# A change to a kernel

A Trainium2 kernel in raw Bass. Each change is traced through the code before it is run; then its result is given, and at the end why.

## The inputs

From the reference program:

~~~python
kernel_name = 'mk_adj_resnorm_d1_adj_r2_7d141e'
_drawn_inputs = setup_inputs
def setup_inputs(seed: int=0):
    np.random.seed(seed)
    _w = jnp.asarray
    def _rec_inputs():
        import jax
        import jax.numpy as jnp
        _gk = jax.random.key(seed)
        x = -0.0001538 + 1 * jax.random.normal(jax.random.fold_in(_gk, 1), (128, 128, 384), jnp.float32)
        _a = jax.random.bernoulli(jax.random.fold_in(_gk, 2), 0.125, (128, 128, 128))
        _a = jnp.logical_or(_a, jnp.swapaxes(_a, -1, -2))
        _a = jnp.logical_or(_a, jnp.eye(128, dtype=bool))
        adj = _a
        return (x, adj)
    x, adj = _rec_inputs()
    def _L0_gnn_setup():
        import jax, jax.numpy as jnp
        import numpy as np
        B, S, H = (4, 1024, 384)
        NUM_HEADS = 6
        HEAD_SIZE = H // NUM_HEADS
        NEG = -9000000000000000.0
        def _heads(x):
            b, s, _ = x.shape
            return x.reshape(b, s, NUM_HEADS, HEAD_SIZE).transpose(0, 2, 1, 3)
        key = jax.random.key(seed)
        ks = jax.random.split(key, 10)
        seq_inputs = jax.random.normal(ks[0], (B, S, H), dtype=jnp.float32)
        gm = jax.random.randint(ks[1], (B, S, S), 0, 2) > 0
        graph_mask = gm | jnp.eye(S, dtype=bool)[None]
        sc = 1.0 / np.sqrt(H)
        Wq = jax.random.normal(ks[2], (H, H), dtype=jnp.float32) * sc
        bq = jnp.zeros((H,), dtype=jnp.float32)
        Wk = jax.random.normal(ks[3], (H, H), dtype=jnp.float32) * sc
        bk = jnp.zeros((H,), dtype=jnp.float32)
        Wv = jax.random.normal(ks[4], (H, H), dtype=jnp.float32) * sc
        bv = jnp.zeros((H,), dtype=jnp.float32)
        Wf = jax.random.normal(ks[5], (H, H), dtype=jnp.float32) * sc
        bf = jnp.zeros((H,), dtype=jnp.float32)
        return {'seq_inputs': seq_inputs, 'Wq': Wq, 'bq': bq, 'Wk': Wk, 'bk': bk, 'Wv': Wv, 'bv': bv, 'Wf': Wf, 'bf': bf, 'graph_mask': graph_mask}
    _L0_gnn_all = _L0_gnn_setup()
    _L0_gnn_in = {k: v for k, v in _L0_gnn_all.items() if k in ('Wq', 'bq', 'Wk', 'bk', 'Wv', 'bv', 'Wf', 'bf')}
    del _L0_gnn_all
    return {'x': x, 'adj': adj, 'L0_gnn_Wq': _L0_gnn_in['Wq'], 'L0_gnn_bq': _L0_gnn_in['bq'], 'L0_gnn_Wk': _L0_gnn_in['Wk'], 'L0_gnn_bk': _L0_gnn_in['bk'], 'L0_gnn_Wv': _L0_gnn_in['Wv'], 'L0_gnn_bv': _L0_gnn_in['bv'], 'L0_gnn_Wf': _L0_gnn_in['Wf'], 'L0_gnn_bf': _L0_gnn_in['bf']}
def setup_inputs(seed=0):
    import zlib
    import numpy as np
    out = dict(_drawn_inputs(seed))
    spreads = {'L0_gnn_bq': (0.0, 0.337),
     'L0_gnn_bk': (0.0, 0.8),
     'L0_gnn_bv': (0.0, 0.1),
     'L0_gnn_bf': (0.0, 0.1)}
    factors = {}
    for name, (base, spread) in spreads.items():
        noise = np.random.default_rng([zlib.crc32(name.encode()), seed]).standard_normal(out[name].shape)
        drawn = base * np.exp(spread * noise) if base else spread * noise
        out[name] = jnp.asarray(drawn.astype(out[name].dtype))
    for name, factor in factors.items():
        out[name] = (out[name] * factor).astype(out[name].dtype)
    return out
~~~

## The kernel

This version passes the check below.

~~~python
from contextlib import ExitStack
import concourse.bass as bass
from concourse import mybir
F32 = mybir.dt.float32
F32R = mybir.dt.float32r
U8 = mybir.dt.uint8
ALU = mybir.AluOpType
ACT = mybir.ActivationFunctionType
GRAPHS, TOK, HID = 128, 128, 384
HEAD = 64
HEADS = HID // HEAD
CH = HID // 128
GROUP = 2
QUADS, SIDE = 4, 32
LOAD = 4
RING = 4
V_RING = 6
PT_RING = 3
BF_RING = 5
NEG = -9000000000000000.0
EPS = 1e-05
FLOAT_MAX = 3.4028234663852886e38
FIRST, TAIL = -8, GRAPHS - 2
QK_CHUNKS = ((("q", 0), ("k", 0), ("q", 1)), (("k", 1), ("q", 2), ("k", 2)))
class Slot:
    def __init__(self, n):
        self.n, self.j = n, n % RING
    def at(self, d):
        return self.n + d
    def turn(self, d, ring, by=16):
        return by * ((self.n + d) // ring) + by
    def has(self, d):
        return 0 <= self.n + d < GRAPHS
    def after(self, d):
        return self.n >= d
    def qk(self):
        return -2 <= self.n < GRAPHS - 2
    def before(self):
        return Slot(self.n - 1)
    def half(self, d):
        return (self.j + d) % 2
    def parity(self, d):
        return (self.j + d) % 4 // 2
SLOTS = tuple(Slot(n) for n in range(FIRST, TAIL))
FLIPS = (slice(0, 512), slice(512, 768))
def at(g, d):
    return Slot(g + d)
def build(nc, x, adj, Wq, bq, Wk, bk, Wv, bv, Wf, bf, out):
    with ExitStack() as ctx:
        def sb(name, shape, dt=F32):
            return ctx.enter_context(nc.sbuf_tensor(name, shape, dt))
        def ps(name, shape):
            return ctx.enter_context(nc.psum_tensor(name, shape, F32))
        def sem(name):
            return ctx.enter_context(nc.semaphore(name))
        stages = {w: sb(f"stage_{w}", [128, CH, HID]) for w in "qkvf"}
        stage = {w: stages[w][:] for w in "qkvf"}
        w_hi = {w: sb(f"w{w}_hi", [128, CH, HID], F32R) for w in "qkvf"}
        w_lo = {w: sb(f"w{w}_lo", [128, CH, HID], F32R) for w in "qkvf"}
        b_col = {w: sb(f"b{w}_col", [128, CH]) for w in "qkv"}
        bf_row = sb("bf_row", [128, HID])
        out_bias = sb("out_bias", [128, HID])
        bv_rows = sb("bv_rows", [128, CH, 128])
        minus_half = sb("minus_half", [128, 1])
        ident = sb("ident", [128, 128])
        x_in = sb("x_in", [TOK, RING, HID])
        x_quad = sb("x_quad", [128, 2, LOAD * QUADS, CH * SIDE])
        xt = sb("xt", [128, 2, CH * TOK])
        x_bf = sb("x_bf", [TOK, BF_RING, HID])
        adj_in = sb("adj_in", [TOK, RING, TOK], U8)
        edge_bias = sb("edge_bias", [TOK, 2, TOK])
        xt_hi = sb("xt_hi", [128, 2, CH, GROUP * TOK], F32R)
        xt_lo = sb("xt_lo", [128, 2, CH, GROUP * TOK], F32R)
        q_hi = sb("q_hi", [128, 2, CH, GROUP * TOK], F32R)
        q_lo = sb("q_lo", [128, 2, CH, GROUP * TOK], F32R)
        k_hi = sb("k_hi", [128, 2, CH, GROUP, 2 * TOK], F32R)
        k_lo = sb("k_lo", [128, 2, CH, GROUP, 2 * TOK], F32R)
        v_hi = sb("v_hi", [TOK, V_RING, HID], F32R)
        v_lo = sb("v_lo", [TOK, V_RING, HID], F32R)
        neg_scores = sb("neg_scores", [TOK, HEADS * TOK])
        neg_max = sb("neg_max", [TOK, 2, HEADS])
        probs = sb("probs", [TOK, 2, HEADS * TOK])
        prob_sum = sb("prob_sum", [TOK, 2, HEADS])
        prob_inv = sb("prob_inv", [TOK, 2, HEADS])
        turned = sb("turned", [TOK, 2, QUADS, HEADS * SIDE])
        pt = sb("pt", [TOK, PT_RING, QUADS * HEADS * SIDE])
        pt_hi = sb("pt_hi", [TOK, 2, HEADS * TOK], F32R)
        pt_lo = sb("pt_lo", [TOK, 2, HEADS * TOK], F32R)
        ctx_hi = sb("ctx_hi", [128, CH, TOK], F32R)
        ctx_lo = sb("ctx_lo", [128, CH, TOK], F32R)
        resid = sb("resid", [TOK, 2, HID])
        stats = sb("stats", [TOK, 6])
        mean_var = sb("mean_var", [TOK, 2, 2])
        var_eps = sb("var_eps", [TOK, 2])
        rstd = sb("rstd", [TOK, 2])
        shift = sb("shift", [TOK, 2])
        normed = sb("normed", [TOK, 2, HID])
        moved = nc.dram_tensor("moved", (2, TOK, QUADS, HEADS * SIDE), F32, kind="Internal").ap()
        sc_ps = ps("sc_ps", [TOK, 1024])
        pc_ps = ps("pc_ps", [128, 1024])
        ac_ps = ps("ac_ps", [128, 1024])
        b_ps = ps("b_ps", [128, 512])
        a_ps, c_ps = ac_ps[:, 0:512], ac_ps[:, 512:1024]
        o_ps = ps("o_ps", [TOK, 512])
        qk_ps = (a_ps, b_ps, c_ps)
        pcs = (pc_ps, ac_ps)
        ctx_his, ctx_los = (ctx_hi, q_hi[:, 0, :, 0:TOK]), (ctx_lo, q_lo[:, 0, :, 0:TOK])
        w_loaded = {w: sem(f"w{w}_loaded") for w in "qkvf"}
        cols_loaded, bf_loaded = sem("cols_loaded"), sem("bf_loaded")
        consts_made, keys_zeroed = sem("consts_made"), sem("keys_zeroed")
        ident_zeroed, ident_made = sem("ident_zeroed"), sem("ident_made")
        q_scaled, bq_scaled = sem("q_scaled"), sem("bq_scaled")
        ones_made, bv_repeated, bv_projected = sem("ones_made"), sem("bv_repeated"), sem("bv_projected")
        out_bias_made = sem("out_bias_made")
        w_hi_made, w_lo_made = sem("w_hi_made"), sem("w_lo_made")
        x_loaded = [sem(f"x_loaded{j}") for j in range(RING)]
        quads_loaded = [sem(f"quads_loaded{j}") for j in range(2)]
        adj_loaded = [sem(f"adj_loaded{j}") for j in range(RING)]
        stored = [sem(f"stored{j}") for j in range(2)]
        blocks_out = [sem(f"blocks_out{j}") for j in range(2)]
        pt_loaded = [sem(f"pt_loaded{j}") for j in range(PT_RING)]
        scores_done = [sem(f"scores_done{i}") for i in range(2)]
        qk_done = [sem(f"qk_done{c}") for c in range(CH)]
        ctx_done, proj_done, v_done = sem("ctx_done"), sem("proj_done"), sem("v_done")
        probs_flipped = sem("probs_flipped")
        exp_done = [sem(f"exp_done{p}") for p in range(CH)]
        pt_hi_done, pt_hi_here = sem("pt_hi_done"), sem("pt_hi_here")
        qk_hi_done = [sem(f"qk_hi_done{c}") for c in range(CH)]
        ctx_hi_done, xt_hi_done, v_hi_done = sem("ctx_hi_done"), sem("xt_hi_done"), sem("v_hi_done")
        normed_done = sem("normed_done")
        masked = [sem(f"masked{p}") for p in range(CH)]
        qk_lo_done = [sem(f"qk_lo_done{c}") for c in range(CH)]
        xt_done, turned_done = sem("xt_done"), sem("turned_done")
        ctx_lo_done, v_lo_done = sem("ctx_lo_done"), sem("v_lo_done")
        inv_done, resid_done, stats_done = sem("inv_done"), sem("resid_done"), sem("stats_done")
        mean_done = sem("mean_done")
        edges_done, x_bf_done, probs_done = sem("edges_done"), sem("x_bf_done"), sem("probs_done")
        xt_lo_done, pt_lo_done, pt_lo_here = sem("xt_lo_done"), sem("pt_lo_done"), sem("pt_lo_here")
        eps_added, rstd_made, shift_made = sem("eps_added"), sem("rstd_made"), sem("shift_made")
        block = ctx.enter_context(nc.Block())
        @block.sync
        def _(sp):
            def load_weight(w, W):
                for quad in range(QUADS):
                    part, rows = slice(SIDE * quad, SIDE * (quad + 1)), slice(96 * quad, 96 * (quad + 1))
                    sp.dma_start(stage[w][part], W[rows].rearrange("(c j) n -> j c n", j=SIDE)).then_inc(w_loaded[w], 16)
            def load_quad(group, quad):
                four = x[LOAD * group:LOAD * (group + 1)].rearrange("g (f i) c -> i (g f) c", i=SIDE)
                sp.dma_start(x_quad[SIDE * quad:SIDE * (quad + 1), group % 2],
                             four[:, :, 96 * quad:96 * (quad + 1)]).then_inc(quads_loaded[group % 2], 16)
            def load_quads(group):
                for quad in range(QUADS):
                    load_quad(group, quad)
            load_weight("q", Wq)
            load_quads(0)
            load_weight("k", Wk)
            load_weight("v", Wv)
            sp.dma_start(stage["f"], Wf.rearrange("(c p) n -> p c n", p=128)).then_inc(w_loaded["f"], 64)
            load_quads(1)
            def load_x(s):
                jx = (s.j + 2) % RING
                if s.after(2):
                    sp.wait_ge(x_bf_done, s.at(-1))
                sp.dma_start(x_in[:, jx, :], x[s.at(2)]).then_inc(x_loaded[jx], 16)
            def load_edges(s):
                if s.after(0):
                    sp.wait_ge(edges_done, s.at(1))
                sp.dma_start(adj_in[:, s.j, :], adj[s.at(4)]).then_inc(adj_loaded[s.j], 16)
            def store(s):
                sp.wait_ge(normed_done, s.at(-5))
                sp.dma_start(out[s.at(-6)], normed[:, s.half(0), :]).then_inc(stored[s.half(0)], 16)
            def move_blocks(s):
                r, to, old = s.half(1), s.at(-1) % PT_RING, s.at(-3) % PT_RING
                sp.wait_ge(turned_done, s.at(0))
                if s.after(3):
                    sp.wait_ge(pt_loaded[old], s.turn(-3, PT_RING, 64))
                sp.dma_start(moved[r], turned[:, r]).then_inc(blocks_out[r], 16)
                sp.wait_ge(blocks_out[r], s.turn(-1, 2))
                if s.after(4):
                    sp.wait_ge(pt_lo_done, s.at(-3))
                for b in range(QUADS):
                    sp.dma_start(pt[SIDE * b:SIDE * (b + 1), to, :].rearrange("i (a n) -> i a n", a=QUADS),
                                 moved[r, :, b, :].rearrange("(a i) n -> i a n", i=SIDE)).then_inc(pt_loaded[to], 16)
            def slot(s):
                if s.has(2):
                    load_x(s)
                if s.has(4):
                    load_edges(s)
                if s.has(-6):
                    store(s)
                if s.has(-1):
                    move_blocks(s)
                group, place = divmod(s.n + 9, LOAD)
                if place == 0 and 2 <= group < GRAPHS // LOAD:
                    sp.wait_ge(xt_done, LOAD * (group - 1))
                    load_quads(group)
            for s in SLOTS:
                slot(s)
            move_blocks(at(125, 1))
            for g in range(TAIL - 6, GRAPHS):
                store(at(g, 6))
            for j in range(2):
                sp.wait_ge(stored[j], 16 * GRAPHS // 2)
        @block.gpsimd
        def _(pool):
            nc.gpsimd.memset(ident[:], 0.0).then_inc(ident_zeroed, 1)
            pool.wait_ge(ident_zeroed, 1)
            nc.gpsimd.affine_select(out=ident[:], in_=ident[:], compare_op=ALU.not_equal, fill=1.0, base=0,
                                    pattern=[[-1, 128]], channel_multiplier=1).then_inc(ident_made, 1)
            nc.gpsimd.memset(minus_half[:], -0.5).then_inc(consts_made, 1)
            pool.wait_ge(consts_made, 1)
            def edges(s):
                ja = (s.j + 1) % RING
                pool.wait_ge(adj_loaded[ja], s.turn(1, RING))
                if s.after(1):
                    pool.wait_ge(masked[CH - 1], s.at(0))
                nc.gpsimd.tensor_scalar(edge_bias[:, s.half(1), :], adj_in[:, ja, :], -1.0, -NEG,
                                        ALU.add, ALU.mult).then_inc(edges_done, 1)
            def xt_low(s):
                cols = slice(s.half(0) * TOK, (s.half(0) + 1) * TOK)
                pool.wait_ge(xt_hi_done, s.at(5))
                nc.gpsimd.tensor_tensor(xt_lo[:, s.parity(0), :, cols],
                                        xt[:, s.half(0), :].rearrange("p (c t) -> p c t", c=CH),
                                        xt_hi[:, s.parity(0), :, cols].bitcast(F32),
                                        ALU.subtract).then_inc(xt_lo_done, 1)
            def x_and_bias(s):
                pool.wait_ge(x_loaded[s.j], s.turn(0, RING))
                if s.n == 0:
                    pool.wait_ge(out_bias_made, 1)
                if s.after(BF_RING):
                    pool.wait_ge(resid_done, s.at(1 - BF_RING))
                nc.gpsimd.tensor_tensor(x_bf[:, s.n % BF_RING, :], x_in[:, s.j, :], out_bias[:], ALU.add).then_inc(x_bf_done, 1)
            def pt_low(s):
                r, at = s.half(0), s.at(-2) % PT_RING
                pool.wait_ge(pt_hi_done, s.at(-1))
                nc.gpsimd.tensor_tensor(pt_lo[:, r, :].rearrange("k (h a j) -> k h a j", h=HEADS, a=QUADS),
                                        pt[:, at, :].rearrange("k (a h j) -> k h a j", h=HEADS, a=QUADS),
                                        pt_hi[:, r, :].bitcast(F32).rearrange("k (h a j) -> k h a j", h=HEADS, a=QUADS),
                                        ALU.subtract).then_inc(pt_lo_done, 1)
            def spread(s):
                h = s.half(0)
                pool.wait_ge(mean_done, s.at(-3))
                nc.gpsimd.tensor_scalar(var_eps[:, h:h + 1], mean_var[:, h, 1:2], EPS, None,
                                        ALU.add).then_inc(eps_added, 1)
                pool.wait_ge(eps_added, s.at(-3))
                nc.gpsimd.tensor_tensor(rstd[:, h:h + 1], var_eps[:, h:h + 1], minus_half[:],
                                        ALU.pow).then_inc(rstd_made, 1)
                pool.wait_ge(rstd_made, s.at(-3))
                nc.gpsimd.tensor_scalar(shift[:, h:h + 1], mean_var[:, h, 0:1], rstd[:, h:h + 1], -1.0,
                                        ALU.mult, ALU.mult).then_inc(shift_made, 1)
            def normalised(s):
                pool.wait_ge(inv_done, s.at(1))
                p = probs[:, s.half(0), :].rearrange("q (h k) -> q h k", h=HEADS)
                r = prob_inv[:, s.half(0), :].unsqueeze(2).to_broadcast([TOK, HEADS, TOK])
                nc.gpsimd.tensor_tensor(p, p, r, ALU.mult).then_inc(probs_done, 1)
            def slot(s):
                if s.has(1):
                    edges(s)
                if s.has(4):
                    xt_low(s)
                if s.has(0):
                    x_and_bias(s)
                if s.before().has(-2):
                    pt_low(s.before())
                if s.before().has(-4):
                    spread(s.before())
                if s.has(0):
                    normalised(s)
            for s in SLOTS:
                slot(s)
            edges(at(127, -1))
            pt_low(at(123, 2))
            x_and_bias(at(126, 0))
            pt_low(at(124, 2))
            normalised(at(126, 0))
            spread(at(121, 4))
            pt_low(at(125, 2))
            normalised(at(127, 0))
            spread(at(122, 4))
            spread(at(123, 4))
            x_and_bias(at(127, 0))
            for g in range(124, GRAPHS):
                spread(at(g, 4))
        @block.scalar
        def _(act):
            for w, b in (("q", bq), ("k", bk), ("v", bv)):
                act.dma_start(b_col[w][:], b.rearrange("(c p) -> p c", p=128),
                              allow_slow_non_contiguous=True).then_inc(cols_loaded, 16)
            act.dma_start(bf_row[:], bf.rearrange("(a n) -> a n", a=1).partition_broadcast(128)).then_inc(bf_loaded, 16)
            def weight_high(w):
                if w == "q":
                    act.wait_ge(q_scaled, 1)
                else:
                    act.wait_ge(w_loaded[w], 64)
                nc.scalar.copy(w_hi[w][:], stage[w]).then_inc(w_hi_made, 1)
            def xt_high(s):
                act.wait_ge(xt_done, s.at(5))
                nc.scalar.copy(xt_hi[:, s.parity(0), :, s.half(0) * TOK:(s.half(0) + 1) * TOK],
                               xt[:, s.half(0), :].rearrange("p (c t) -> p c t", c=CH)).then_inc(xt_hi_done, 1)
            def pt_high(s):
                r, at = s.half(0), s.at(-2) % PT_RING
                act.wait_ge(pt_loaded[at], s.turn(-2, PT_RING, 64))
                nc.scalar.copy(pt_hi[:, r, :].rearrange("k (h a j) -> k h a j", h=HEADS, a=QUADS),
                               pt[:, at, :].rearrange("k (a h j) -> k h a j", h=HEADS, a=QUADS)).then_inc(pt_hi_done, 1)
            def exps(s, p):
                act.wait_ge(masked[p], s.at(1))
                for h in (2 * p, 2 * p + 1):
                    cols = slice(h * TOK, (h + 1) * TOK)
                    last = nc.scalar.activation(probs[:, s.half(0), cols], neg_scores[:, cols], ACT.Exp, scale=-1.0,
                                                bias=neg_max[:, s.half(0), h:h + 1],
                                                accum_out=prob_sum[:, s.half(0), h:h + 1])
                last.then_inc(exp_done[p], 1)
            def qk_high(s, i):
                par, (w, c) = s.parity(2), QK_CHUNKS[s.j % 2][i]
                src = qk_ps[i][:, 0:GROUP * TOK]
                if s.n == -2:
                    act.wait_ge(cols_loaded, 48)
                    act.wait_ge(bq_scaled, 1)
                act.wait_ge(qk_done[i], s.at(3))
                if w == "q":
                    nc.scalar.activation(q_hi[:, par, c, :], src, ACT.Identity,
                                         bias=b_col["q"][:, c:c + 1]).then_inc(qk_hi_done[i], 1)
                else:
                    for h in range(2):
                        rows = slice(HEAD * h, HEAD * (h + 1))
                        last = nc.scalar.activation(
                            k_hi[rows, par, c, :, h * TOK:(h + 1) * TOK],
                            src[rows, :].rearrange("p (g t) -> p g t", g=GROUP), ACT.Identity,
                            bias=b_col["k"][rows, c:c + 1])
                    last.then_inc(qk_hi_done[i], 1)
            def ctx_high(s, place=0):
                act.wait_ge(ctx_done, s.at(-2))
                pc3 = pcs[place][:, 0:CH * 256].rearrange("p (c n) -> p c n", c=CH)
                for h in range(2):
                    rows = slice(HEAD * h, HEAD * (h + 1))
                    last = nc.scalar.copy(ctx_his[place][rows], pc3[rows, :, h * TOK:(h + 1) * TOK])
                last.then_inc(ctx_hi_done, 1)
            def v_high(s):
                act.wait_ge(v_done, s.at(2))
                nc.scalar.copy(v_hi[:, s.at(1) % V_RING, :], b_ps[:, 0:HID]).then_inc(v_hi_done, 1)
            def norm(s):
                h = s.half(0)
                act.wait_ge(shift_made, s.at(-3))
                if s.after(6):
                    act.wait_ge(stored[h], s.turn(-6, 2))
                nc.scalar.activation(normed[:, h, :], resid[:, h, :], ACT.Identity, scale=rstd[:, h:h + 1],
                                     bias=shift[:, h:h + 1]).then_inc(normed_done, 1)
            def slot(s):
                if s.has(4):
                    xt_high(s)
                if s.before().has(-2):
                    pt_high(s.before())
                if s.has(0):
                    exps(s, 0)
                if s.qk():
                    qk_high(s, 1)
                    qk_high(s, 0)
                if s.before().has(-3):
                    ctx_high(s.before())
                if s.qk():
                    qk_high(s, 2)
                if s.has(0):
                    exps(s, 1)
                if s.has(1):
                    v_high(s)
                if s.has(0):
                    exps(s, 2)
                if s.before().has(-4):
                    norm(s.before())
            weight_high("q")
            weight_high("k")
            for s in SLOTS:
                if s.n == -2:
                    weight_high("v")
                    weight_high("f")
                slot(s)
            def pt_high_here(g):
                for i, cols in enumerate(FLIPS):
                    act.wait_ge(probs_flipped, 2 * (g - TAIL) + i + 1)
                    nc.scalar.copy(pt_hi[:, g % 2, cols], sc_ps[:, cols]).then_inc(pt_hi_here, 1)
            pt_high(at(123, 2))
            exps(at(126, 0), 0)
            exps(at(126, 0), 1)
            ctx_high(at(122, 3))
            exps(at(126, 0), 2)
            pt_high(at(124, 2))
            exps(at(127, 0), 0)
            ctx_high(at(123, 3), 1)
            exps(at(127, 0), 1)
            exps(at(127, 0), 2)
            pt_high(at(125, 2))
            ctx_high(at(124, 3), 0)
            v_high(at(127, -1))
            norm(at(121, 4))
            pt_high_here(126)
            norm(at(122, 4))
            ctx_high(at(125, 3), 1)
            pt_high_here(127)
            norm(at(123, 4))
            ctx_high(at(126, 3), 0)
            norm(at(124, 4))
            ctx_high(at(127, 3), 1)
            for g in range(125, GRAPHS):
                norm(at(g, 4))
        @block.vector
        def _(dve):
            k_zero = [t[rows, :, :, :, cols] for t in (k_hi, k_lo)
                      for rows, cols in ((slice(0, 64), slice(TOK, 2 * TOK)), (slice(64, 128), slice(0, TOK)))]
            for t in k_zero:
                for par in range(2):
                    last = nc.vector.memset(t[:, par].rearrange("p c g k -> p (c g) k").bitcast(F32), 0.0)
            last.then_inc(keys_zeroed, 1)
            nc.vector.memset(bv_rows[:], 1.0).then_inc(ones_made, 1)
            dve.wait_ge(cols_loaded, 48)
            nc.vector.tensor_scalar(b_col["q"][:], b_col["q"][:], 0.125, None, ALU.mult).then_inc(bq_scaled, 1)
            dve.wait_ge(ones_made, 1)
            for c in range(CH):
                nc.vector.tensor_scalar(bv_rows[:, c, :], bv_rows[:, c, :], b_col["v"][:, c:c + 1], None,
                                        ALU.mult).then_inc(bv_repeated, 1)
            dve.wait_ge(w_loaded["q"], 64)
            nc.vector.tensor_scalar(stage["q"], stage["q"], 0.125, None, ALU.mult).then_inc(q_scaled, 1)
            def weight_low(i, w):
                dve.wait_ge(w_hi_made, i + 1)
                nc.vector.tensor_tensor(w_lo[w][:], stage[w], w_hi[w][:].bitcast(F32),
                                        ALU.subtract).then_inc(w_lo_made, 1)
            def residual(s):
                dve.wait_ge(proj_done, s.at(-3))
                if s.n > TAIL:
                    dve.wait_ge(normed_done, s.at(-5))
                nc.vector.tensor_tensor(resid[:, s.half(0), :], o_ps[:, 0:HID], x_bf[:, s.at(-4) % BF_RING, :],
                                        ALU.add).then_inc(resid_done, 1)
            def x_turned(s):
                four, g = divmod(s.n + 5, LOAD)
                dve.wait_ge(quads_loaded[four % 2], 64 * (four // 2) + 64)
                if s.after(-3):
                    dve.wait_ge(xt_lo_done, s.at(4))
                nc.vector.transpose(xt[:, s.half(1), :], x_quad[:, four % 2, QUADS * g:QUADS * (g + 1), :].rearrange(
                    "p f (c j) -> p c f j", c=CH)).then_inc(xt_done, 1)
            def masked_max(s, p):
                if p == 0:
                    dve.wait_ge(edges_done, s.at(1))
                if p != 1:
                    dve.wait_ge(scores_done[p // 2], s.at(1))
                if s.n == GRAPHS - 1:
                    dve.wait_ge(exp_done[p], s.at(0))
                for h in (2 * p, 2 * p + 1):
                    cols = slice(h * TOK, (h + 1) * TOK)
                    last = nc.vector.tensor_tensor_reduce(
                        out=neg_scores[:, cols], in0=sc_ps[:, cols], in1=edge_bias[:, s.half(0), :], scale=-1.0,
                        scalar=FLOAT_MAX, op0=ALU.add, op1=ALU.min,
                        accum_out=neg_max[:, s.half(0), h:h + 1])
                last.then_inc(masked[p], 1)
            def probs_turned(s):
                r = s.half(1)
                dve.wait_ge(probs_done, s.at(0))
                if s.after(3):
                    dve.wait_ge(blocks_out[r], s.turn(-3, 2))
                nc.vector.transpose(turned[:, r], probs[:, r, :].rearrange(
                    "q (h b j) -> q b h j", h=HEADS, b=QUADS)).then_inc(turned_done, 1)
            def statistics(s):
                dve.wait_ge(resid_done, s.at(-3))
                nc.vector.bn_stats(stats[:], resid[:, s.half(0), :]).then_inc(stats_done, 1)
            def mean_and_var(s):
                dve.wait_ge(stats_done, s.at(-3))
                nc.vector.bn_aggr(mean_var[:, s.half(0), :], stats[:]).then_inc(mean_done, 1)
            def qk_low(s, i):
                par, (w, c) = s.parity(2), QK_CHUNKS[s.j % 2][i]
                src = qk_ps[i][:, 0:GROUP * TOK]
                dve.wait_ge(qk_hi_done[i], s.at(3))
                if w == "q":
                    nc.vector.scalar_tensor_tensor(out=q_lo[:, par, c, :], in0=src, scalar=b_col["q"][:, c:c + 1],
                                                   in1=q_hi[:, par, c, :].bitcast(F32), op0=ALU.add,
                                                   op1=ALU.subtract).then_inc(qk_lo_done[i], 1)
                else:
                    for h in range(2):
                        rows, cols = slice(HEAD * h, HEAD * (h + 1)), slice(h * TOK, (h + 1) * TOK)
                        last = nc.vector.scalar_tensor_tensor(
                            out=k_lo[rows, par, c, :, cols], in0=src[rows, :].rearrange("p (g t) -> p g t", g=GROUP),
                            scalar=b_col["k"][rows, c:c + 1], in1=k_hi[rows, par, c, :, cols].bitcast(F32),
                            op0=ALU.add, op1=ALU.subtract)
                    last.then_inc(qk_lo_done[i], 1)
            def ctx_low(s, place=0):
                dve.wait_ge(ctx_hi_done, s.at(-2))
                pc3 = pcs[place][:, 0:CH * 256].rearrange("p (c n) -> p c n", c=CH)
                for h in range(2):
                    rows = slice(HEAD * h, HEAD * (h + 1))
                    last = nc.vector.tensor_tensor(ctx_los[place][rows], pc3[rows, :, h * TOK:(h + 1) * TOK],
                                                   ctx_his[place][rows].bitcast(F32), ALU.subtract)
                last.then_inc(ctx_lo_done, 1)
            def v_low(s):
                r = s.at(1) % V_RING
                dve.wait_ge(v_hi_done, s.at(2))
                nc.vector.tensor_tensor(v_lo[:, r, :], b_ps[:, 0:HID], v_hi[:, r, :].bitcast(F32),
                                        ALU.subtract).then_inc(v_lo_done, 1)
            def inverse_sums(s):
                dve.wait_ge(exp_done[CH - 1], s.at(1))
                nc.vector.reciprocal(prob_inv[:, s.half(0), :], prob_sum[:, s.half(0), :]).then_inc(inv_done, 1)
            def slot(s):
                if s.before().has(-4):
                    residual(s.before())
                if s.has(5):
                    x_turned(s)
                if s.has(0):
                    masked_max(s, 0)
                    masked_max(s, 1)
                if s.has(-1):
                    probs_turned(s)
                if s.before().has(-4):
                    statistics(s.before())
                if s.qk():
                    qk_low(s, 1)
                if s.before().has(-4):
                    mean_and_var(s.before())
                if s.qk():
                    qk_low(s, 0)
                if s.before().has(-3):
                    ctx_low(s.before())
                if s.has(0):
                    masked_max(s, 2)
                if s.qk():
                    qk_low(s, 2)
                if s.has(1):
                    v_low(s)
                if s.has(0):
                    inverse_sums(s)
            for s in SLOTS:
                if s.n == -3:
                    weight_low(0, "q")
                    weight_low(1, "k")
                if s.n == -2:
                    weight_low(2, "v")
                if s.n == 0:
                    dve.wait_ge(bf_loaded, 16)
                    dve.wait_ge(bv_projected, 1)
                    nc.vector.tensor_tensor(out_bias[:], o_ps[:, 0:HID], bf_row[:], ALU.add).then_inc(out_bias_made, 1)
                    weight_low(3, "f")
                slot(s)
            def pt_low_here(g):
                for i, cols in enumerate(FLIPS):
                    dve.wait_ge(pt_hi_here, 2 * (g - TAIL) + i + 1)
                    nc.vector.tensor_tensor(pt_lo[:, g % 2, cols], sc_ps[:, cols], pt_hi[:, g % 2, cols].bitcast(F32),
                                            ALU.subtract).then_inc(pt_lo_here, 1)
            def moments(g):
                statistics(at(g, 4))
                mean_and_var(at(g, 4))
            probs_turned(at(125, 1))
            for p in range(CH):
                masked_max(at(126, 0), p)
            residual(at(121, 4))
            ctx_low(at(122, 3))
            masked_max(at(127, 0), 0)
            moments(121)
            masked_max(at(127, 0), 1)
            inverse_sums(at(126, 0))
            masked_max(at(127, 0), 2)
            ctx_low(at(123, 3), 1)
            residual(at(122, 4))
            moments(122)
            ctx_low(at(124, 3), 0)
            inverse_sums(at(127, 0))
            residual(at(123, 4))
            v_low(at(127, -1))
            pt_low_here(126)
            moments(123)
            ctx_low(at(125, 3), 1)
            residual(at(124, 4))
            pt_low_here(127)
            moments(124)
            ctx_low(at(126, 3), 0)
            residual(at(125, 4))
            moments(125)
            ctx_low(at(127, 3), 1)
            residual(at(126, 4))
            moments(126)
            residual(at(127, 4))
            moments(127)
        @block.tensor
        def _(pe):
            def product(out_ps, pairs):
                for i, (s_hi, s_lo, m_hi, m_lo) in enumerate(pairs):
                    nc.tensor.matmul(out_ps, s_hi, m_hi, start=(i == 0), stop=False)
                    nc.tensor.matmul(out_ps, s_lo, m_hi, start=False, stop=False)
                    last = nc.tensor.matmul(out_ps, s_hi, m_lo, start=False, stop=(i == len(pairs) - 1))
                return last
            def scores(s):
                par = s.parity(0)
                here = slice(s.half(0) * TOK, (s.half(0) + 1) * TOK)
                pe.wait_ge(qk_lo_done[CH - 1], s.at(2 if s.j % 2 == 0 else 1))
                if s.after(1):
                    pe.wait_ge(masked[CH - 1], s.at(0))
                for p in range(CH):
                    last = product(sc_ps[:, p * 256:(p + 1) * 256],
                                   [(q_hi[:, par, p, here], q_lo[:, par, p, here],
                                     k_hi[:, par, p, s.half(0), :], k_lo[:, par, p, s.half(0), :])])
                    if p >= 1:
                        last.then_inc(scores_done[p - 1], 1)
            def qk_products(s, i):
                par, (w, c) = s.parity(2), QK_CHUNKS[s.j % 2][i]
                cols = slice(c * 128, (c + 1) * 128)
                if i == 1:
                    if s.n == -2:
                        pe.wait_ge(w_lo_made, 2)
                    pe.wait_ge(xt_lo_done, s.at(4) if s.has(3) else GRAPHS)
                if i == 1 and s.after(0):
                    pe.wait_ge(v_lo_done, s.at(1))
                elif s.after(-1):
                    pe.wait_ge(qk_lo_done[i], s.at(2))
                product(qk_ps[i][:, 0:GROUP * TOK],
                        [(w_hi[w][:, ci, cols], w_lo[w][:, ci, cols], xt_hi[:, par, ci, :], xt_lo[:, par, ci, :])
                         for ci in range(CH)]).then_inc(qk_done[i], 1)
            def context(s, place=0):
                v, r, g = s.at(-3) % V_RING, s.half(1), s.at(-3)
                if s.after(4) and place == 0 and g < TAIL - 2:
                    pe.wait_ge(ctx_lo_done, s.at(-3))
                if g >= TAIL - 2:
                    pe.wait_ge(ctx_lo_done, s.at(-4))
                if g < TAIL:
                    pe.wait_ge(pt_lo_done, s.at(-2))
                else:
                    pe.wait_ge(pt_lo_here, 2 * (g - TAIL) + 2)
                if not s.qk():
                    pe.wait_ge(v_lo_done, s.at(-2))
                for p in range(CH):
                    two = slice(p * 128, (p + 1) * 128)
                    moving = slice(p * 256, (p + 1) * 256)
                    last = product(pcs[place][:, moving],
                                   [(v_hi[:, v, two], v_lo[:, v, two], pt_hi[:, r, moving], pt_lo[:, r, moving])])
                last.then_inc(ctx_done, 1)
            def values(s):
                here = slice(s.half(1) * TOK, (s.half(1) + 1) * TOK)
                par = s.parity(1)
                if s.n == -1:
                    pe.wait_ge(w_lo_made, 3)
                if s.qk():
                    pe.wait_ge(qk_lo_done[1], s.at(3))
                else:
                    pe.wait_ge(v_lo_done, s.at(1))
                product(b_ps[:, 0:HID], [(xt_hi[:, par, c, here], xt_lo[:, par, c, here], w_hi["v"][:, c, :],
                                          w_lo["v"][:, c, :]) for c in range(CH)]).then_inc(v_done, 1)
            def projection(s, place=0):
                if s.n == 3:
                    pe.wait_ge(out_bias_made, 1)
                    pe.wait_ge(w_lo_made, 4)
                pe.wait_ge(ctx_lo_done, s.at(-2))
                if s.after(4):
                    pe.wait_ge(resid_done, s.at(-3))
                product(o_ps[:, 0:HID], [(ctx_his[place][:, c, :], ctx_los[place][:, c, :], w_hi["f"][:, c, :],
                                          w_lo["f"][:, c, :])
                                         for c in range(CH)]).then_inc(proj_done, 1)
            def slot(s):
                if s.has(0):
                    scores(s)
                if s.qk():
                    qk_products(s, 1)
                    qk_products(s, 0)
                if s.before().has(-3):
                    context(s.before())
                if s.qk():
                    qk_products(s, 2)
                if s.has(1):
                    values(s)
                if s.before().has(-3):
                    projection(s.before())
            pe.wait_ge(keys_zeroed, 1)
            for s in SLOTS:
                slot(s)
                if s.n == -1:
                    pe.wait_ge(bv_repeated, CH)
                    pe.wait_ge(w_loaded["f"], 64)
                    for c in range(CH):
                        last = nc.tensor.matmul(o_ps[:, 0:HID], bv_rows[:, c, :], stage["f"][:, c, :], start=(c == 0),
                                                stop=(c == CH - 1))
                    last.then_inc(bv_projected, 1)
            def flip_probs(g):
                pe.wait_ge(ident_made, 1)
                pe.wait_ge(probs_done, g + 1)
                for i, two in enumerate(FLIPS):
                    if g == TAIL:
                        pe.wait_ge(masked[CH - 1], GRAPHS)
                    else:
                        pe.wait_ge(pt_lo_here, 2 * (g - TAIL) - 1 + i)
                    for at_col in range(two.start, two.stop, TOK):
                        cols = slice(at_col, at_col + TOK)
                        last = nc.tensor.transpose(sc_ps[:, cols], probs[:, g % 2, cols], ident[:])
                    last.then_inc(probs_flipped, 1)
            scores(at(126, 0))
            context(at(122, 3))
            scores(at(127, 0))
            values(at(127, -1))
            pe.wait_ge(qk_lo_done[0], TAIL + 2)
            pe.wait_ge(qk_lo_done[2], TAIL + 2)
            context(at(123, 3), 1)
            projection(at(122, 3))
            context(at(124, 3), 0)
            flip_probs(126)
            projection(at(123, 3), 1)
            context(at(125, 3), 1)
            projection(at(124, 3), 0)
            flip_probs(127)
            context(at(126, 3), 0)
            projection(at(125, 3), 1)
            context(at(127, 3), 1)
            projection(at(126, 3), 0)
            projection(at(127, 3), 1)
_INS = ["x", "adj"] + [f"L0_gnn_{n}" for n in ("Wq", "bq", "Wk", "bk", "Wv", "bv", "Wf", "bf")]
def kernel(**inputs):
    import numpy as _np
    import concourse.bacc as _bacc
    from concourse import mybir as _mybir
    from concourse.bass_utils import run_bass_kernel_spmd as _run
    nc = _bacc.Bacc("TRN2", target_bir_lowering=False, num_devices=1)
    arrays, args = {}, []
    for name in _INS:
        a = _np.ascontiguousarray(inputs[name])
        arrays[f"in_{name}_dram"] = a
        args.append(nc.dram_tensor(f"in_{name}_dram", a.shape, _mybir.dt.from_np(a.dtype), kind="ExternalInput").ap())
    args.append(nc.dram_tensor("out_dram", (GRAPHS, TOK, HID), F32, kind="ExternalOutput").ap())
    build(nc, *args)
    r = _run(nc, [arrays], core_ids=[0])
    return r.results[0]["out_dram"]
~~~

## The check

Each version is built for the chip and then run in the instruction-level simulator with its race detector on. The run must end, and the outputs must be finite and agree with the reference within bounds. A version can fail by a data race, a semaphore race, a deadlock, NaN or inf, wrong values, a read of memory that it has not written, or a refusal by the build. The simulator fills memory that was never written with NaN and refuses most reads of bytes that still belong to an earlier tile. The race detector takes semaphore waits and drains, with what follows from them, as order. Queue order serves between TensorE's matmuls and transposes, except in the row-tile case below; on another engine it does not order a compute instruction's write after an earlier compute instruction's read, whatever the distance. It also counts as data races, when nothing orders them, two engines on one PSUM bank and 32-partition quadrant, reads included; two matmuls from different row tiles of one tiling mode into one bank and quadrant; and two Pool instructions in which different Q7 cores both read or both write the same 16 partitions, the cores being counted from each operand's start partition. A wait on an engine's compute instruction covers its earlier compute instructions. Most reads of SBUF or PSUM bytes last written under another tensor's name are refused, padding included.

## Change 1, to the kernel above

~~~diff
--- before.py
+++ after.py
@@ -104,6 +104,8 @@
         o_ps = ps("o_ps", [TOK, 512])
         qk_ps = (a_ps, b_ps, c_ps)
         pcs = (pc_ps, ac_ps)
+        def o_place(g):
+            return b_ps if g > TAIL - 4 and g % 2 == 1 else o_ps
         ctx_his, ctx_los = (ctx_hi, q_hi[:, 0, :, 0:TOK]), (ctx_lo, q_lo[:, 0, :, 0:TOK])
         w_loaded = {w: sem(f"w{w}_loaded") for w in "qkvf"}
         cols_loaded, bf_loaded = sem("cols_loaded"), sem("bf_loaded")
@@ -127,7 +129,7 @@
         pt_hi_done, pt_hi_here = sem("pt_hi_done"), sem("pt_hi_here")
         qk_hi_done = [sem(f"qk_hi_done{c}") for c in range(CH)]
         ctx_hi_done, xt_hi_done, v_hi_done = sem("ctx_hi_done"), sem("xt_hi_done"), sem("v_hi_done")
-        normed_done = sem("normed_done")
+        normed_done, last_normed = sem("normed_done"), sem("last_normed")
         masked = [sem(f"masked{p}") for p in range(CH)]
         qk_lo_done = [sem(f"qk_lo_done{c}") for c in range(CH)]
         xt_done, turned_done = sem("xt_done"), sem("turned_done")
@@ -167,7 +169,10 @@
                     sp.wait_ge(edges_done, s.at(1))
                 sp.dma_start(adj_in[:, s.j, :], adj[s.at(4)]).then_inc(adj_loaded[s.j], 16)
             def store(s):
-                sp.wait_ge(normed_done, s.at(-5))
+                if s.at(-6) == GRAPHS - 1:
+                    sp.wait_ge(last_normed, 1)
+                else:
+                    sp.wait_ge(normed_done, s.at(-5))
                 sp.dma_start(out[s.at(-6)], normed[:, s.half(0), :]).then_inc(stored[s.half(0)], 16)
             def move_blocks(s):
                 r, to, old = s.half(1), s.at(-1) % PT_RING, s.at(-3) % PT_RING
@@ -245,6 +250,8 @@
                 pool.wait_ge(eps_added, s.at(-3))
                 nc.gpsimd.tensor_tensor(rstd[:, h:h + 1], var_eps[:, h:h + 1], minus_half[:],
                                         ALU.pow).then_inc(rstd_made, 1)
+                if s.at(-4) == GRAPHS - 1:
+                    return
                 pool.wait_ge(rstd_made, s.at(-3))
                 nc.gpsimd.tensor_scalar(shift[:, h:h + 1], mean_var[:, h, 0:1], rstd[:, h:h + 1], -1.0,
                                         ALU.mult, ALU.mult).then_inc(shift_made, 1)
@@ -268,19 +275,21 @@
                     normalised(s)
             for s in SLOTS:
                 slot(s)
+            pt_low(at(123, 2))
             edges(at(127, -1))
-            pt_low(at(123, 2))
-            x_and_bias(at(126, 0))
+            spread(at(121, 4))
             pt_low(at(124, 2))
             normalised(at(126, 0))
-            spread(at(121, 4))
             pt_low(at(125, 2))
+            x_and_bias(at(126, 0))
+            spread(at(122, 4))
             normalised(at(127, 0))
-            spread(at(122, 4))
             spread(at(123, 4))
+            spread(at(124, 4))
+            spread(at(125, 4))
             x_and_bias(at(127, 0))
-            for g in range(124, GRAPHS):
-                spread(at(g, 4))
+            spread(at(126, 4))
+            spread(at(127, 4))
         @block.scalar
         def _(act):
             for w, b in (("q", bq), ("k", bk), ("v", bv)):
@@ -374,33 +383,34 @@
                     weight_high("v")
                     weight_high("f")
                 slot(s)
-            def pt_high_here(g):
-                for i, cols in enumerate(FLIPS):
-                    act.wait_ge(probs_flipped, 2 * (g - TAIL) + i + 1)
-                    nc.scalar.copy(pt_hi[:, g % 2, cols], sc_ps[:, cols]).then_inc(pt_hi_here, 1)
+            def pt_high_here(g, i):
+                act.wait_ge(probs_flipped, 2 * (g - TAIL) + i + 1)
+                nc.scalar.copy(pt_hi[:, g % 2, FLIPS[i]], sc_ps[:, FLIPS[i]]).then_inc(pt_hi_here, 1)
             pt_high(at(123, 2))
+            act.wait_ge(ctx_done, 123)
+            pt_high(at(124, 2))
+            ctx_high(at(122, 3))
             exps(at(126, 0), 0)
             exps(at(126, 0), 1)
-            ctx_high(at(122, 3))
+            ctx_high(at(123, 3), 1)
+            v_high(at(127, -1))
             exps(at(126, 0), 2)
-            pt_high(at(124, 2))
             exps(at(127, 0), 0)
-            ctx_high(at(123, 3), 1)
-            exps(at(127, 0), 1)
-            exps(at(127, 0), 2)
             pt_high(at(125, 2))
             ctx_high(at(124, 3), 0)
-            v_high(at(127, -1))
             norm(at(121, 4))
-            pt_high_here(126)
+            exps(at(127, 0), 1)
+            pt_high_here(126, 0)
+            exps(at(127, 0), 2)
+            pt_high_here(126, 1)
+            ctx_high(at(125, 3), 1)
             norm(at(122, 4))
-            ctx_high(at(125, 3), 1)
-            pt_high_here(127)
+            pt_high_here(127, 0)
+            pt_high_here(127, 1)
+            ctx_high(at(126, 3), 0)
             norm(at(123, 4))
-            ctx_high(at(126, 3), 0)
-            norm(at(124, 4))
             ctx_high(at(127, 3), 1)
-            for g in range(125, GRAPHS):
+            for g in range(124, GRAPHS - 1):
                 norm(at(g, 4))
         @block.vector
         def _(dve):
@@ -427,7 +437,8 @@
                 dve.wait_ge(proj_done, s.at(-3))
                 if s.n > TAIL:
                     dve.wait_ge(normed_done, s.at(-5))
-                nc.vector.tensor_tensor(resid[:, s.half(0), :], o_ps[:, 0:HID], x_bf[:, s.at(-4) % BF_RING, :],
+                    dve.wait_ge(x_bf_done, s.at(-3))
+                nc.vector.tensor_tensor(resid[:, s.half(0), :], o_place(s.at(-4))[:, 0:HID], x_bf[:, s.at(-4) % BF_RING, :],
                                         ALU.add).then_inc(resid_done, 1)
             def x_turned(s):
                 four, g = divmod(s.n + 5, LOAD)
@@ -535,37 +546,45 @@
                     nc.vector.tensor_tensor(out_bias[:], o_ps[:, 0:HID], bf_row[:], ALU.add).then_inc(out_bias_made, 1)
                     weight_low(3, "f")
                 slot(s)
-            def pt_low_here(g):
-                for i, cols in enumerate(FLIPS):
-                    dve.wait_ge(pt_hi_here, 2 * (g - TAIL) + i + 1)
-                    nc.vector.tensor_tensor(pt_lo[:, g % 2, cols], sc_ps[:, cols], pt_hi[:, g % 2, cols].bitcast(F32),
-                                            ALU.subtract).then_inc(pt_lo_here, 1)
+            def pt_low_here(g, i):
+                cols = FLIPS[i]
+                dve.wait_ge(pt_hi_here, 2 * (g - TAIL) + i + 1)
+                nc.vector.tensor_tensor(pt_lo[:, g % 2, cols], sc_ps[:, cols], pt_hi[:, g % 2, cols].bitcast(F32),
+                                        ALU.subtract).then_inc(pt_lo_here, 1)
             def moments(g):
                 statistics(at(g, 4))
                 mean_and_var(at(g, 4))
+            def norm_here(s):
+                h = s.half(0)
+                dve.wait_ge(rstd_made, s.at(-3))
+                dve.wait_ge(stored[h], s.turn(-6, 2))
+                nc.vector.tensor_scalar(normed[:, h, :], resid[:, h, :], mean_var[:, h, 0:1], rstd[:, h:h + 1],
+                                        ALU.subtract, ALU.mult).then_inc(last_normed, 1)
+            residual(at(121, 4))
             probs_turned(at(125, 1))
             for p in range(CH):
                 masked_max(at(126, 0), p)
-            residual(at(121, 4))
+            moments(121)
             ctx_low(at(122, 3))
             masked_max(at(127, 0), 0)
-            moments(121)
+            v_low(at(127, -1))
             masked_max(at(127, 0), 1)
             inverse_sums(at(126, 0))
+            residual(at(122, 4))
+            ctx_low(at(123, 3), 1)
+            moments(122)
             masked_max(at(127, 0), 2)
-            ctx_low(at(123, 3), 1)
-            residual(at(122, 4))
-            moments(122)
             ctx_low(at(124, 3), 0)
+            residual(at(123, 4))
+            moments(123)
+            pt_low_here(126, 0)
             inverse_sums(at(127, 0))
-            residual(at(123, 4))
-            v_low(at(127, -1))
-            pt_low_here(126)
-            moments(123)
+            pt_low_here(126, 1)
             ctx_low(at(125, 3), 1)
             residual(at(124, 4))
-            pt_low_here(127)
             moments(124)
+            pt_low_here(127, 0)
+            pt_low_here(127, 1)
             ctx_low(at(126, 3), 0)
             residual(at(125, 4))
             moments(125)
@@ -574,6 +593,7 @@
             moments(126)
             residual(at(127, 4))
             moments(127)
+            norm_here(at(127, 4))
         @block.tensor
         def _(pe):
             def product(out_ps, pairs):
@@ -642,9 +662,12 @@
                     pe.wait_ge(out_bias_made, 1)
                     pe.wait_ge(w_lo_made, 4)
                 pe.wait_ge(ctx_lo_done, s.at(-2))
-                if s.after(4):
+                if s.at(-3) > TAIL - 4:
+                    pe.wait_ge(resid_done, s.at(-4))
+                    pe.wait_ge(v_lo_done, GRAPHS)
+                elif s.after(4):
                     pe.wait_ge(resid_done, s.at(-3))
-                product(o_ps[:, 0:HID], [(ctx_his[place][:, c, :], ctx_los[place][:, c, :], w_hi["f"][:, c, :],
+                product(o_place(s.at(-3))[:, 0:HID], [(ctx_his[place][:, c, :], ctx_los[place][:, c, :], w_hi["f"][:, c, :],
                                           w_lo["f"][:, c, :])
                                          for c in range(CH)]).then_inc(proj_done, 1)
             def slot(s):
@@ -683,21 +706,21 @@
                         cols = slice(at_col, at_col + TOK)
                         last = nc.tensor.transpose(sc_ps[:, cols], probs[:, g % 2, cols], ident[:])
                     last.then_inc(probs_flipped, 1)
+            context(at(122, 3))
             scores(at(126, 0))
-            context(at(122, 3))
-            scores(at(127, 0))
             values(at(127, -1))
             pe.wait_ge(qk_lo_done[0], TAIL + 2)
             pe.wait_ge(qk_lo_done[2], TAIL + 2)
             context(at(123, 3), 1)
+            scores(at(127, 0))
             projection(at(122, 3))
             context(at(124, 3), 0)
+            projection(at(123, 3), 1)
             flip_probs(126)
-            projection(at(123, 3), 1)
             context(at(125, 3), 1)
             projection(at(124, 3), 0)
+            context(at(126, 3), 0)
             flip_probs(127)
-            context(at(126, 3), 0)
             projection(at(125, 3), 1)
             context(at(127, 3), 1)
             projection(at(126, 3), 0)
~~~

### Trace

1. The diff, in order.
- `o_place(g)`: odd graphs above 122 (123, 125, 127) project into `b_ps`, the others into `o_ps`.
- New semaphore `last_normed`; `store` of graph 127 waits on it.
- `spread` of graph 127 returns after `rstd_made`, with no `shift`.
- Pool tail reordered.
- ACT tail reordered: `pt_high_here` split by flip, an added `ctx_done >= 123` wait, and `norm` of 127 dropped.
- `residual` gains an `x_bf_done` wait and reads `o_place`.
- DVE tail reordered: `pt_low_here` split, `norm_here(at(127, 4))` added.
- `projection` for graphs above 122 waits on `resid_done` at `s.at(-4)` and `v_lo_done >= 128`.
- PE tail reordered.

2. `b_ps` as a projection bank. Its last other use is `values(at(127,-1))`, read by `v_high` and then `v_low`. `v_low` for 127 raises `v_lo_done` to 128, and projection(123) waits for exactly 128. projection(125), n=128, waits `resid_done >= 124`, which is residual(123), the previous reader of `b_ps`. projection(127) waits 126, residual(125). For `o_ps`, projection(124) waits 123, residual(122); projection(126) waits 125, residual(124). projection(122) takes the `elif`, 122, residual(121). Consecutive projections are in separate banks, so a DVE read beside the next PE write is not on one bank. Writer and reader both use `o_place` of the same graph: closed.

3. Does the early `pt_high(at(124,2))` overwrite `pt_hi[0]` while context(122) reads it? The added `act.wait_ge(ctx_done, 123)` is reached only when context(122) ends. context(122) is now first in the PE tail and needs `ctx_lo_done >= 122` and `pt_lo_done >= 123`, both raised in the loop. `pt_high(at(125,2))` writes `pt_hi[1]` after `ctx_high(123,1)` waited `ctx_done >= 124`. `pt_low` follows by `pt_hi_done`. The flips of 126 come after context(124) on PE, and those of 127 after context(125), so `pt_high_here` and `pt_low_here` overwrite finished operands.

4. The context banks. context(124,0) waits `ctx_lo_done >= 123`, context(125,1) 124, context(126,0) 125, context(127,1) 126: each is the last `ctx_low` of the same place. `ctx_high(124,0)` waits `ctx_done >= 125`, and context(124) follows projection(122) on PE. `ctx_high(125,1)` follows projection(123), 126 follows projection(124), 127 follows projection(125). The place-1 alias in `q_hi[:,0]` is last read as Q by scores(124). scores(126) and scores(127) have `parity(0)` 1, so moving scores(127) after context(123) leaves that alias alone.

5. `sc_ps`. scores(126) waits `masked[2] >= 126`, scores(127) 127, flip(126) 128. flip(127) waits `pt_lo_here >= 1` for bank 0 and 2 for bank 1. With the split functions, increments still come as 126/0, 126/1, 127/0, 127/1, so the counts keep their meaning. context(126) before flip(127) needs `pt_lo_here >= 2`, already implied by 126 alone.

6. Same-engine write after read on DVE: `stats` is one buffer. Can statistics(123) overwrite while mean_and_var(122) reads? `dve.wait_ge(resid_done, 124)` waits on residual(123), a later DVE instruction than mean_and_var(122), and a wait covers the earlier ones. The same wait guards every graph. `resid`: residual(121) follows exp_done[2] of 125, and ACT issued norm(119) before that. residual(122) follows `exp_done[0] >= 127`, past norm(120). From 123 on `normed_done >= s.at(-5)` gives 122, 123, ..., 126.

7. `mean_var`, `rstd`, `shift`. mean_and_var(121) follows `probs_done >= 126`; normalised(125) comes after spread(120) on Pool. mean_and_var(123) follows norm(121), which waited `shift_made >= 122`, so Pool has read. Spread(123), with its write of `rstd[1]`, waits `mean_done >= 124`, again past norm(121). The pattern holds through 127: residual(127) waits `normed_done >= 126`, norm(125).

8. `norm_here`, n=131, h=1. `rstd_made >= 128` comes from spread(127) before its return; through `eps_added` and `mean_done` it also covers the mean. `stored[1] >= 16*(125//2)+16 = 1008`: odd graphs 1 to 125 are 63 stores, 1008. SP cannot issue store(127) before `last_normed`. The operands are fp32 SBUF at partition 0 with two fp32 `[128,1]` scalars, legal on VectorE. The value is `(resid - mean) * rstd`, the same as scale and shift. ACT runs norms 124, 125, 126, so `normed_done` ends at 127, what store(126) asks. Each of the 128 outputs has one writer.

9. Deadlock, by hand. DVE: masked_max(126) needs scores(126), after context(122). ctx_low(122) needs ACT's third tail step; its pt_high(124) needs SP's move_blocks(125), fed by DVE slot 125. masked_max(127,0) needs edges(127), behind pt_low(123) only, and scores(127), behind context(123), fed by pt_low(123). v_low(127) needs v_high, behind ctx_high(123). inverse_sums(126) needs exps(126,2), next on ACT. projection(122) needs ctx_low(122), already issued.

10. Continuing: ctx_low(124) needs context(124), so pt_low(124), behind spread(121), which needs moments(121): earlier on DVE. residual(123) needs norm(121), next on ACT after ctx_high(124), and projection(123), which needs ctx_low(123) and v_low(127): earlier. pt_low_here(126,0) needs flip(126), so normalised(126) with `inv_done >= 127`: earlier. inverse_sums(127) needs exps(127,2), which ACT issues after pt_high_here(126,0); no DVE step between is needed. residual(124) needs norm(122), from spread(122), moments(122): earlier. flip(127) needs normalised(127), `inv_done >= 128`: earlier.

11. The end. residual(125) needs norm(123), behind ctx_high(126), from context(126), fed by pt_low_here(126): earlier. ctx_low(127) needs context(127), with `pt_lo_here >= 4` and `ctx_lo_done >= 126`: earlier. residual(126) needs `x_bf_done >= 127`; x_and_bias(126) precedes spread(122) on Pool and writes ring slot 1 after `resid_done >= 122`, residual(121). residual(127) needs x_and_bias(127), behind spread(125), which needs `mean_done >= 126`, moments(125): earlier. x_and_bias(127) overwrites slot 2 after `resid_done >= 123`, residual(122). No cycle appears.

12. Weighed: no unordered access, stuck wait or wrong index was found. The riskiest new access is projection(123) writing `b_ps`, closed by `pe.wait_ge(v_lo_done, GRAPHS)`; next is `norm_here` writing `normed[:,1]`, closed by `stored[1] >= 1008`. The forecast is a pass.

Verdict before the run: it passes the check (chance of passing: 91 in 100).

### Result

The version passed the check.

## Why change 1 passed

A near version failed with a semaphore race:

~~~text
SemaphoreRace: DVE (I-12666) increments semaphore 155:normed_done from 127 to 128 and is not ordered after SP (I-2109)'s wait for it >= 127, which can be met by Activation (I-8083) (incremented it to 127) and also by this update: on hardware the wait may pass after either.
~~~

From that version to this one (the hunks that bear on the fault; 7 others are left out):

~~~diff
--- before.py
+++ after.py
@@ -105,4 +105,6 @@
         qk_ps = (a_ps, b_ps, c_ps)
         pcs = (pc_ps, ac_ps)
+        def o_place(g):
+            return b_ps if g > TAIL - 4 and g % 2 == 1 else o_ps
         ctx_his, ctx_los = (ctx_hi, q_hi[:, 0, :, 0:TOK]), (ctx_lo, q_lo[:, 0, :, 0:TOK])
         w_loaded = {w: sem(f"w{w}_loaded") for w in "qkvf"}
@@ -128,5 +130,5 @@
         qk_hi_done = [sem(f"qk_hi_done{c}") for c in range(CH)]
         ctx_hi_done, xt_hi_done, v_hi_done = sem("ctx_hi_done"), sem("xt_hi_done"), sem("v_hi_done")
-        normed_done = sem("normed_done")
+        normed_done, last_normed = sem("normed_done"), sem("last_normed")
         masked = [sem(f"masked{p}") for p in range(CH)]
         qk_lo_done = [sem(f"qk_lo_done{c}") for c in range(CH)]
@@ -168,5 +170,8 @@
                 sp.dma_start(adj_in[:, s.j, :], adj[s.at(4)]).then_inc(adj_loaded[s.j], 16)
             def store(s):
-                sp.wait_ge(normed_done, s.at(-5))
+                if s.at(-6) == GRAPHS - 1:
+                    sp.wait_ge(last_normed, 1)
+                else:
+                    sp.wait_ge(normed_done, s.at(-5))
                 sp.dma_start(out[s.at(-6)], normed[:, s.half(0), :]).then_inc(stored[s.half(0)], 16)
             def move_blocks(s):
@@ -691,19 +707,19 @@
                         last = nc.tensor.transpose(sc_ps[:, cols], probs[:, g % 2, cols], ident[:])
                     last.then_inc(probs_flipped, 1)
+            context(at(122, 3))
             scores(at(126, 0))
-            context(at(122, 3))
-            scores(at(127, 0))
             values(at(127, -1))
             pe.wait_ge(qk_lo_done[0], TAIL + 2)
             pe.wait_ge(qk_lo_done[2], TAIL + 2)
             context(at(123, 3), 1)
+            scores(at(127, 0))
             projection(at(122, 3))
             context(at(124, 3), 0)
+            projection(at(123, 3), 1)
             flip_probs(126)
-            projection(at(123, 3), 1)
             context(at(125, 3), 1)
             projection(at(124, 3), 0)
+            context(at(126, 3), 0)
             flip_probs(127)
-            context(at(126, 3), 0)
             projection(at(125, 3), 1)
             context(at(127, 3), 1)
~~~

The easiest place to break is the final normalisation, which moves from ACT to DVE. `normed_done` counts norms issued in order by ACT, and SP waits on its values graph by graph. Here `norm_here` ends in `.then_inc(last_normed, 1)`, and `store` of graph 127 takes `sp.wait_ge(last_normed, 1)`. So `normed_done` keeps one incrementing engine and ends at 127, the value that store(126) awaits.

The near version's incrementing DVE line is not among the hunks printed, but its message says that DVE raised `normed_done` from 127 to 128, unordered after SP's wait for >= 127, which ACT's increment or this one could meet. In the code that wait is store(126)'s. DVE does wait `normed_done >= 126` in residual(127), but nothing it waits on follows norm(126) or SP's wait. Had DVE's increment come before norm(126)'s, 127 would have been reached with `normed[:, 0]` unfinished. The rule behind the message: a wait must not be satisfiable by another engine's increment that is ordered neither after the wait nor after the increments that the wait counted.

The second exposed place is `b_ps` as a projection bank: `pe.wait_ge(v_lo_done, GRAPHS)` holds projection(123) until `v_low` of graph 127 has read it, and `pe.wait_ge(resid_done, s.at(-4))` holds 125 and 127.

The trace in hindsight. The forecast was right. Step 8 traced `norm_here`, its `stored[1] >= 1008` (63 odd graphs, 1 to 125, times 16) and `normed_done` ending at 127, which store(126) needs. It did not say why a separate semaphore is used: with no further order, a shared one would give that wait two possible incrementers. Step 2 recounts correctly: 128 for `v_lo_done`, then `resid_done` 124 and 126 for graphs 125 and 127.

Step 6 holds: the wait in `statistics` is `resid_done >= g + 1`, raised by residual(g), and in the tail each residual(g) is issued after the moments of graph g - 1, residual(126) and residual(127) included.

The pass settles the tail order questions of steps 9 to 11 in the simulator; a chip run is not run.

To carry over. When the last item of an in-order counted series moves to another engine, check whether a wait for an earlier count could be met by the new engine's increment; a separate semaphore, as here, removes that second incrementer.
